# A change to a kernel

A Trainium2 kernel in Tile. Each change is traced through the code before it is run; then its result is given, and at the end why.

## The inputs

From the reference program:

~~~python
kernel_name = 'mk_gnn_resnorm_d1_gnn_128_55a191'
def setup_inputs(seed: int = 0):
    np.random.seed(seed)
    _w = jnp.asarray
    def _rec_inputs():
        import jax
        import jax.numpy as jnp
        _gk = jax.random.key(seed)
        x = -1.785e-05 + 0.08841 * jax.random.normal(jax.random.fold_in(_gk, 1), (50000, 128), jnp.float32)
        _s = jax.random.randint(jax.random.fold_in(_gk, 2), (400000,), 0, 50000, jnp.int32)
        _d = jax.random.randint(jax.random.fold_in(_gk, 3), (400000,), 0, 50000, jnp.int32)
        _loop = jnp.arange(50000, dtype=jnp.int32)
        src = jnp.concatenate([_s, _d, _loop])
        dst = jnp.concatenate([_d, _s, _loop])
        _o = jnp.argsort(dst, stable=True)
        src = src[_o]
        dst = dst[_o]
        edge_type_16 = jax.random.randint(jax.random.fold_in(_gk, 12), (850000,), 0, 16, jnp.int32)
        return x, src, dst, edge_type_16
    x, src, dst, edge_type_16 = _rec_inputs()
    def _L0_gnn_setup():
        import jax, jax.numpy as jnp
        import numpy as np
        N_ENT = 50000
        N_REL = 16
        N_BASES = 8
        H_DIM = 128
        N_EDGES = 800000
        def _rgcn_layer(h, src, dst, rel, basis, w_comp, loop_w, bias):
            W = jnp.einsum('rb,bio->rio', w_comp, basis)
            seg = dst.astype(jnp.int32) * N_REL + rel.astype(jnp.int32)
            agg = jax.ops.segment_sum(h[src], seg, num_segments=N_ENT * N_REL)
            agg = agg.reshape(N_ENT, N_REL, -1)
            msg = jnp.einsum('nri,rio->no', agg, W)
            out = msg + h @ loop_w + bias
            return jax.nn.relu(out)
        key = jax.random.key(seed)
        ks = jax.random.split(key, 12)
        s = 1.0 / np.sqrt(H_DIM)
        inp = {'entity_emb': jax.random.normal(ks[0], (N_ENT, H_DIM), jnp.float32) * s, 'basis1': jax.random.normal(ks[1], (N_BASES, H_DIM, H_DIM), jnp.float32) * s, 'w_comp1': jax.random.normal(ks[2], (N_REL, N_BASES), jnp.float32) * (1.0 / np.sqrt(N_BASES)), 'loop_w1': jax.random.normal(ks[3], (H_DIM, H_DIM), jnp.float32) * s, 'bias1': jnp.zeros((H_DIM,), jnp.float32), 'basis2': jax.random.normal(ks[4], (N_BASES, H_DIM, H_DIM), jnp.float32) * s, 'w_comp2': jax.random.normal(ks[5], (N_REL, N_BASES), jnp.float32) * (1.0 / np.sqrt(N_BASES)), 'loop_w2': jax.random.normal(ks[6], (H_DIM, H_DIM), jnp.float32) * s, 'bias2': jnp.zeros((H_DIM,), jnp.float32), 'src': jax.random.randint(ks[7], (N_EDGES,), 0, N_ENT, jnp.int32), 'dst': jax.random.randint(ks[8], (N_EDGES,), 0, N_ENT, jnp.int32), 'rel_type': jax.random.randint(ks[9], (N_EDGES,), 0, N_REL, jnp.int32)}
        return inp
    _L0_gnn_all = _L0_gnn_setup()
    _L0_gnn_in = {k: v for k, v in _L0_gnn_all.items() if k in ('basis1', 'w_comp1', 'loop_w1', 'bias1', 'basis2', 'w_comp2', 'loop_w2', 'bias2', )}
    del _L0_gnn_all
    return {
        "x": x,
        "src": src,
        "dst": dst,
        "edge_type_16": edge_type_16,
        "L0_gnn_basis1": _L0_gnn_in["basis1"],
        "L0_gnn_w_comp1": _L0_gnn_in["w_comp1"],
        "L0_gnn_loop_w1": _L0_gnn_in["loop_w1"],
        "L0_gnn_bias1": _L0_gnn_in["bias1"],
        "L0_gnn_basis2": _L0_gnn_in["basis2"],
        "L0_gnn_w_comp2": _L0_gnn_in["w_comp2"],
        "L0_gnn_loop_w2": _L0_gnn_in["loop_w2"],
        "L0_gnn_bias2": _L0_gnn_in["bias2"],
    }
~~~

## The kernel

This version passes the check below. Parts that the changes do not touch are left out, as marked.

~~~python
from contextlib import ExitStack
import concourse.bass as bass
import concourse.tile as tile
from concourse import mybir
from concourse._compat import with_exitstack
from concourse.bass import ds
F32 = mybir.dt.float32
I32 = mybir.dt.int32
BF16 = mybir.dt.bfloat16
U8 = mybir.dt.uint8
U16 = mybir.dt.uint16
AF = mybir.ActivationFunctionType
OP = mybir.AluOpType
AX = mybir.AxisListType
PSUM = bass.MemoryType.PSUM
DRAM = bass.MemoryType.DRAM
P = 128
EPR = 850000
ROW = 10
WN = 12
K = P // WN
S = K * WN
RUN = 672
HALF = K // 2
LIVE = HALF * P
BITS = 6
LK = 64
LBITS = 10
FETCH = 2
AT = 8
PER = 5
Q = AT // 2
BANK = 512
WEIGHTS = AT * PER * 8
BITS_AT_ONCE = BANK - WEIGHTS
RING = 6
J = 4
NEAR = 128
BATCH = 4
LAG = BATCH + 2
FIRST = 16
EPS = 1e-5
def divisor(n, most):
    return max(d for d in range(1, most + 1) if n % d == 0)
@with_exitstack
def tile_rgcn_resnorm(
    ctx: ExitStack,
    tc: tile.TileContext,
    x: bass.AP,
    edges: bass.AP,
    row_last: bass.AP,
    basis1: bass.AP,
    w_comp1: bass.AP,
    loop_w1: bass.AP,
    bias1: bass.AP,
    basis2: bass.AP,
    w_comp2: bass.AP,
    loop_w2: bass.AP,
    bias2: bass.AP,
    out: bass.AP,
):
    nc = tc.nc
    N, D = x.shape
    NR, NB = w_comp1.shape
    E = edges.shape[1] // 3
    R, M = -(-E // RUN), E - N
    C = -(-M // (K * P))
    NG = -(-R // P)
    GN, NGR = J * P, -(-N // (J * P))
    T = P // NR // 2
    ROWS = list(range(0, 2 * C, P)) if 2 * C <= P else [0, FIRST, *range(P - 8, 2 * C, P)]
    NP = NG * P * LIVE
    def needed(j):
        end = min(2 * C, ROWS[j + 1] if j + 1 < len(ROWS) else 2 * C) * LIVE
        return min(NG - 1, -(-(end + LIVE) * E // (M * RUN * P)) - 1) if j else 0
    assert D == P and N >= P and edges.shape[0] == 1 and AT * NR == P and PER * NB * WN <= BANK and 2 * K * NB + NB * NR + NR + 1 <= WEIGHTS and WN <= NR and T * J <= 2 * K and PER == HALF and S <= P and C >= 4 and M > 0 and N % C == 0 and N % J == 0 and J * D == BANK and C % BATCH == 1 and C > 4 * BATCH and RUN - LK // 2 == LIVE and 2 * C <= NG * P and N <= 1 << 16 and E % ROW == 0
    full, rest = divmod(N, P)
    U = divisor(full, 15)
    assert E < 1 << 24 and 2 * N < 1 << 24
    dram = ctx.enter_context(tc.tile_pool(name="dram", bufs=1, space=DRAM))
    H1 = dram.tile([N, D], F32, name="H1")
    FULL = dram.tile([2 * NP, 2], F32, name="FULL")
    NL = -(-(N + LK) // GN) * GN
    LREL = dram.tile([2 * NL, 1], I32, name="LREL")
    consts = ctx.enter_context(tc.tile_pool(name="consts", bufs=1))
    ps_c = ctx.enter_context(tc.tile_pool(name="ps_c", bufs=1, space=PSUM))
    col = consts.tile([P, P], F32, name="col")
    nc.gpsimd.iota(col, pattern=[[1, P]], base=0, channel_multiplier=0, allow_small_or_imprecise_dtypes=True)
    part = consts.tile([P, 1], F32, name="part")
    nc.gpsimd.iota(part, pattern=[[0, 1]], base=0, channel_multiplier=1, allow_small_or_imprecise_dtypes=True)
    ident = consts.tile([P, P], F32, name="ident")
    nc.vector.tensor_scalar(ident, col, part, None, op0=OP.is_equal)
    fixed = ps_c.tile([P, BANK], F32, name="fixed")
    table = fixed[:, 2 * K * NB : 2 * K * NB + NB * NR].rearrange("p (b r) -> p b r", b=NB)
    of_rel = fixed[:, WEIGHTS - NR - 1 : WEIGHTS]
    nc.vector.tensor_copy(of_rel, col[:, : NR + 1])
    grid = of_rel[:, :WN]
    eps = consts.tile([P, 1], F32, name="eps")
    nc.vector.memset(eps, EPS)
    warm = consts.tile([P, 1], F32, name="warm")
    nc.scalar.copy(warm, eps)
    COMP, BASIS, LOOP, BIAS = [], [], [], []
    def weighed():
        for n, (basis, w_comp, loop_w, bias) in enumerate(
            ((basis1, w_comp1, loop_w1, bias1), (basis2, w_comp2, loop_w2, bias2))
        ):
            bs = consts.tile([P, NB, D], F32, name=f"basis{n}")
            nc.scalar.dma_start(bs, basis.rearrange("b i o -> i b o"))
            BASIS.append(bs)
            wc = consts.tile([P, NR, NB], F32, name=f"comp{n}")
            nc.scalar.dma_start(
                wc, bass.AP(tensor=w_comp.tensor, offset=w_comp.offset, ap=[[0, P], [NB, NR], [1, NB]])
            )
            COMP.append(wc)
            lw = consts.tile([P, D], F32, name=f"loop{n}")
            nc.scalar.dma_start(lw, loop_w)
            LOOP.append(lw)
            b = consts.tile([P, D], F32, name=f"bias{n}")
            nc.scalar.dma_start(b, bass.AP(tensor=bias.tensor, offset=bias.offset, ap=[[0, P], [1, D]]))
            BIAS.append(b)
    ps_a = ctx.enter_context(tc.tile_pool(name="ps_a", bufs=2, space=PSUM))
    ps_o = ctx.enter_context(tc.tile_pool(name="ps_o", bufs=3, space=PSUM))
    ps_n = ctx.enter_context(tc.tile_pool(name="ps_n", bufs=2, space=PSUM))
    def gather(to, of, idx):
        return nc.gpsimd.indirect_dma_start(
            out=to, out_offset=None, in_=of, in_offset=bass.IndirectOffsetOnAxis(ap=idx, axis=0)
        )
    def turned(h, m, sb):
        tp = ps_o.tile([P, BANK], F32, name="po")
        nc.tensor.transpose(tp[:, :m], h, ident[:m, :m])
        hT = sb.tile([P, P], F32, name="hT")
        nc.scalar.copy(hT[:, :m], tp[:, :m])
        return hT[:, :m]
    def column(j, first, ap):
        return bass.AP(tensor=edges.tensor, offset=edges.offset + j * E + first, ap=ap)
    rows = [consts.tile([P, D], F32, name=f"g{i}") for i in range(RING * PER)]
    src = consts.tile([P, 2 * C * HALF], I32, name="src")
    key = consts.tile([P, 2 * C * HALF], U8, name="key")
    rel = consts.tile([P, 2 * C * HALF], U8, name="rel")
    node4 = consts.tile([P, C], F32, name="node4")
    which = consts.tile([P, C, J], U8, name="which")
    col4 = consts.tile([P, 2 * P], F32, name="col4")
    nc.gpsimd.iota(col4, pattern=[[J, 2 * P]], base=0, channel_multiplier=0, allow_small_or_imprecise_dtypes=True)
    first_of = consts.tile([1, C], F32, name="first_of")
    apart_by = consts.tile([P, 1], F32, name="apart_by")
    bad = consts.tile([1, 1], I32, name="bad")
    squares = consts.tile([P, NG], F32, name="squares")
    odd = consts.tile([P, 1], F32, name="odd")
    picked = consts.tile([P, 5 * NG + len(ROWS) + 2], F32, name="picked")
    ones = consts.tile([P, 1], F32, name="ones")
    place = consts.tile([P, RUN], F32, name="place")
    bit = fixed[:, WEIGHTS:].bitcast(I32)
    spread = [consts.tile([HALF, S], F32, name=f"spread{h}") for h in range(2)]
    within = consts.tile([P, 1], F32, name="within")
    odd_i = consts.tile([P, 1], I32, name="odd_i")
    nc.gpsimd.iota(odd_i, pattern=[[0, 1]], base=0, channel_multiplier=1)
    nc.vector.tensor_scalar(odd_i, odd_i, 1, None, op0=OP.bitwise_and)
    nc.vector.tensor_copy(odd, odd_i)
    nc.vector.tensor_scalar(apart_by, odd, float(NP), None, op0=OP.mult)
    nc.vector.memset(ones, 1.0)
    nc.gpsimd.iota(place, pattern=[[1, RUN]], base=0, channel_multiplier=0, allow_small_or_imprecise_dtypes=True)
    nc.vector.memset(squares, 0.0)
    nc.vector.memset(picked, 0.0)
    def set_up(pool):
        for h in range(2):
            nc.gpsimd.iota(
                spread[h],
                pattern=[[1, S]],
                base=-h * HALF * WN,
                channel_multiplier=-WN,
                allow_small_or_imprecise_dtypes=True,
            )
            ahead = pool.tile([HALF, S], F32, name="ahead")
            nc.vector.tensor_scalar(ahead, spread[h], 0.0, None, op0=OP.is_ge)
            nc.vector.scalar_tensor_tensor(spread[h], spread[h], float(WN), ahead, op0=OP.is_lt, op1=OP.mult)
        later = pool.tile([HALF, 1], F32, name="later")
        nc.vector.tensor_scalar(later, part[:HALF], float(HALF), None, op0=OP.add)
        po = ps_o.tile([P, BANK], F32, name="po")
        nc.tensor.matmul(po[:S, :1], spread[0], part[:HALF], start=True, stop=False)
        nc.tensor.matmul(po[:S, :1], spread[1], later, start=False, stop=True)
        nc.vector.scalar_tensor_tensor(within[:S], po[:S, :1], float(-WN), part[:S], op0=OP.mult, op1=OP.add)
        yield
        none = pool.tile([P, NL // P], I32, name="none")
        nc.vector.memset(none, 0)
        for h in range(2):
            nc.sync.dma_start(LREL[h * NL : (h + 1) * NL].rearrange("(p k) o -> p (k o)", p=P), none)
        yield
    def read(j, to, first, step, length, by=nc.sync):
        whole = max(0, min(P, (E - length - first) // step + 1))
        at = j * E + first
        if whole:
            by.dma_start(
                to[:whole], bass.AP(tensor=edges.tensor, offset=edges.offset + at, ap=[[step, whole], [1, length]])
            )
        for row in range(whole, P):
            left = min(E - first - row * step, length)
            if left > 0:
                by.dma_start(
                    to[row : row + 1, :left],
                    bass.AP(tensor=edges.tensor, offset=edges.offset + at + row * step, ap=[[left, 1], [1, left]]),
                )
    def closed_up(word, low, last, bits, wanted=None, within=None):
# ... lines 203 to 215 left out
    def runs(g, pool, asked):
        r0 = g * P
        m = min(P, R - r0)
        word = pool.tile([P, RUN], I32, name="word")
        d_i = pool.tile([P, RUN + 1], I32, name="d_i")
        r_i = pool.tile([P, RUN], I32, name="r_i")
# ... lines 222 to 229 left out
        s_i = pool.tile([P, RUN], I32, name="s_i")
# ... lines 231 to 237 left out
        first = pool.tile([P, 1], F32, name="run_first")
        nc.vector.tensor_copy(first, d_i[:, 0:1])
        k_f = pool.tile([P, RUN], F32, name="k_f")
        nc.vector.tensor_scalar(k_f, d_i[:, :RUN], first, None, op0=OP.subtract)
        filled = nc.scalar.copy(quarters[:, :, 3], r_i)
        loop = pool.tile([P, RUN], F32, name="loop_f")
        nc.vector.tensor_tensor(loop, d_i[:, 1:], d_i[:, :RUN], op=OP.subtract)
        nc.vector.scalar_tensor_tensor(quarters[:, :, 2], loop, 0.0, k_f, op0=OP.is_equal, op1=OP.mult)
        loops = pool.tile([P, 1], F32, name="loops")
        nc.vector.tensor_tensor(loops, d_i[:, RUN:], d_i[:, 0:1], op=OP.subtract)
        taken = pool.tile([P, 1], F32, name="taken")
        if ends:
            nc.vector.tensor_scalar(taken, part, float(m - 1), float(RUN), op0=OP.is_lt, op1=OP.mult)
            some = pool.tile([P, 1], F32, name="some")
# ... lines 252 to 258 left out
        to = pool.tile([P, 1], F32, name="to")
        nc.vector.scalar_tensor_tensor(to, part, float(RUN), first, op0=OP.mult, op1=OP.subtract)
        nc.vector.tensor_scalar(to, to, float(r0 * RUN), 0.0, op0=OP.add, op1=OP.max)
        to_i = pool.tile([P, 1], I32, name="to_i")
        nc.vector.scalar_tensor_tensor(to_i, to, float(NP - LIVE), apart_by, op0=OP.min, op1=OP.add)
        full = pool.tile([P, LIVE, 2], F32, name="full")
# ... lines 265 to 270 left out
        yield from closed_up(
            word, 16, RUN, BITS, within=None if g else pool.tile([P, RUN], I32, name="l_word")
        )
        real = pool.tile([P, LIVE], F32, name="real")
        nc.vector.tensor_scalar(real, place[:, :LIVE], taken, None, op0=OP.is_lt)
        nc.vector.tensor_tensor(full[:, :, 0], halves[:, :LIVE, 0], real, op=OP.mult)
        both = pool.tile([P, LIVE], F32, name="both")
# ... lines 278 to 307 left out
        before = [ROWS[j + 1] for j in range(len(ROWS) - 1) if needed(j) < g]
# ... lines 309 to 316 left out
    def loops_of(g, pool, m, d_i, k_f, r_i, loop, loops, asked):
        word = pool.tile([P, RUN], I32, name="l_word")
# ... lines 319 to 325 left out
        rel = pool.tile([P, LK], I32, name="l_rel")
# ... lines 327 to 329 left out
        to = pool.tile([P, 1], I32, name="l_to")
# ... lines 331 to 340 left out
    def rows_of(j, pool):
        r0 = ROWS[j]
        m = (ROWS[j + 1] if j + 1 < len(ROWS) else 2 * C) - r0
        parts = [pool.tile([P, LIVE, 2], F32, name=name) for name in ("full", "parts")]
# ... lines 345 to 351 left out
        srcf = pool.tile([P, LIVE], F32, name="both")
        nc.vector.tensor_tensor(srcf[:m], parts[0][:m, :, 0], parts[1][:m, :, 0], op=OP.add)
        node = pool.tile([P, RUN], I32, name="word")[:, :LIVE]
# ... lines 355 to 357 left out
        def put(of, to):
            at = to[:, r0 * HALF : (r0 + m) * HALF].rearrange("e (r k) -> e k r", k=HALF)
            for k0 in range(0, HALF, BANK // P):
                n = min(BANK // P, HALF - k0)
                tp = ps_a.tile([P, BANK], F32, name="pa")
                for k in range(n):
                    nc.tensor.transpose(
                        tp[:, k * P : k * P + m], of[:m, (k0 + k) * P : (k0 + k + 1) * P], ident[:m, :m]
                    )
                t = tp[:, : n * P].rearrange("e (k r) -> e k r", r=P)[:, :, :m]
                if to is src:
                    placed = nc.vector.tensor_scalar(at[:, k0 : k0 + n, :], t, float(N - 1), None, op0=OP.min)
                else:
                    placed = nc.scalar.copy(at[:, k0 : k0 + n, :], t)
            return placed
        placed = put(srcf, src)
        begin = pool.tile([P, HALF], F32, name="begin")
        tiles = halves[:m, :, 0].rearrange("p (k e) -> p k e", e=P)
        nc.vector.tensor_copy(begin[:m], tiles[:, :, 0])
        keyf = pool.tile([P, RUN], I32, name="l_word").bitcast(F32)[:, :LIVE]
# ... lines 378 to 383 left out
        if (r0 + m) * LIVE > M:
            last = pool.tile([P, 1], F32, name="last")
# ... lines 386 to 388 left out
            beyond = pool.tile([P, LIVE], F32, name="real")
# ... lines 390 to 393 left out
        relf = pool.tile([P, LIVE], F32, name="relf")
# ... lines 395 to 399 left out
        po = ps_o.tile([P, BANK], F32, name="po")
        nc.tensor.transpose(po[:HALF, :m], begin[:m], ident[:m, :m])
        offs = pool.tile([HALF, P], F32, name="offs")
        nc.scalar.copy(offs[:, :m], po[:HALF, :m])
# ... lines 404 to 407 left out
        po = ps_o.tile([P, BANK], F32, name="po")
        for h in range(2):
            nc.tensor.matmul(po[:S, :cs], spread[h], half[:, :, h], start=h == 0, stop=h == 1)
        at_i = pool.tile([P, P // 2], I32, name="at_i")
        nc.vector.tensor_scalar(at_i[:S, :cs], po[:S, :cs], within[:S], None, op0=OP.add)
        j_i = pool.tile([P, P // 2], I32, name="j_i")
# ... lines 414 to 433 left out
    def count_up(pool):
        last = 5 * NG + len(ROWS)
        off = pool.tile([1, C], F32, name="off_all")
        even = pool.tile([1, C], F32, name="even")
# ... lines 438 to 455 left out
        pick = pool.tile([P, 2], F32, name="pick")
        nc.vector.tensor_reduce(pick[:, 0:1], squares, AX.X, OP.add)
        nc.vector.tensor_reduce(pick[:, 1:2], picked, AX.X, OP.add)
        total = ps_o.tile([P, BANK], F32, name="po")
        nc.tensor.matmul(total[:1, :2], ones[:, 0:1], pick, start=True, stop=True)
        off = pool.tile([1, 2], F32, name="off2")
        nc.vector.tensor_scalar(off[:, 0:1], total[:1, 0:1], float(N), None, op0=OP.not_equal)
# ... lines 463 to 466 left out
    def normed(t, k, m, to, sb):
        st = sb.tile([P, k, 6], F32, name="st")
        mv = sb.tile([P, k, 2], F32, name="mv")
# ... lines 470 to 472 left out
        sd = sb.tile([P, k], F32, name="sd")
        nc.scalar.activation(sd[:m], mv[:m, :, 1], AF.Sqrt, bias=eps[:m])
        yield
        rs = sb.tile([P, k], F32, name="rs")
        nc.vector.reciprocal(rs[:m], sd[:m])
        nm = sb.tile([P, k], F32, name="nm")
# ... lines 479 to 482 left out
    def chunked():
        with (
            tc.tile_pool(name="pr", bufs=1) as pr,
            tc.tile_pool(name="hp", bufs=2) as hp,
            tc.tile_pool(name="sb", bufs=3) as sb,
        ):
            def ks(c):
                return min(K, -(-M // P) - c * K)
            ALONE, halves_of = C - BATCH - 1, [None]
            def nodes(g):
                return min(GN, N - g * GN) // J
            def first(g):
                return max(0, -(-(g * GN - NEAR) // (N // C)) - 1)
            def final(g):
                return min(C - 1, ((g + 1) * GN - 1 + NEAR) // (N // C))
            def of_group(of, g):
                return of[g * GN : g * GN + nodes(g) * J, :].rearrange("(p j) d -> p j d", j=J)
            def summed_over(kinds, k):
                terms = hp.tile([P, 2 * K, NB, NR], F32, name="terms", bufs=1)[:, :k]
                nc.vector.tensor_tensor(
                    terms,
                    kinds[:, :, None, :].to_broadcast([P, k, NB, NR]),
                    table[:, None, :, :].to_broadcast([P, k, NB, NR]),
                    op=OP.mult,
                )
                return terms
            def told_apart(of, by, width, c, name):
                k = sum(ks(i) for i in range(c, min(c + Q, C)))
                apart = hp.tile([P, Q * K, width], U8, name=name, bufs=1)[:, :k]
                nc.vector.tensor_tensor(
                    apart,
                    of[:, None, :width].to_broadcast([P, k, width]),
                    by[:, c * K : c * K + k, None].to_broadcast([P, k, width]),
                    op=OP.is_equal,
                )
                return apart
            def weights(c):
                if c % Q == 0:
                    kinds_of[0] = told_apart(of_rel, rel, NR, c, "kinds")
                at = c % Q * K
                k = ks(c) + (ks(c + 1) if c + 1 < C else 0)
                terms = summed_over(kinds_of[0][:, at : at + k], k)
                yield
                pm = fixed[:, : 2 * K * NB].rearrange("p (k b) -> p k b", b=NB)
                nc.vector.tensor_reduce(pm[:, :k], terms, AX.X, OP.add)
                weighed_for[c] = pm[:, :K]
                weighed_for[c + 1] = pm[:, K:]
                yield
            def loop_weights(g, n):
                few = min(T, NGR - g)
                which_rel = hp.tile([P, 2, T, J], I32, name="lrel", bufs=1)
                for h in range(2):
                    nc.sync.dma_start(
                        which_rel[:, h, :few, :],
                        bass.AP(
                            tensor=LREL.tensor,
                            offset=LREL.offset + h * NL + g * GN,
                            ap=[[J, P], [GN, few], [1, J]],
# ... lines 541 to 543 left out
                both = hp.tile([P, 2, T * J, NR], U8, name="both_kinds", bufs=1)
# ... lines 545 to 556 left out
                lw = hp.tile([P, T * J, NB], F32, name="lw")
                nc.vector.tensor_reduce(lw[:, : few * J], terms, AX.X, OP.add)
                yield lw.rearrange("p (t j) b -> p j t b", t=T)
            def from_itself(g, of, n):
                m = nodes(g)
                h = sb.tile([P, J, D], F32, name="h_own", bufs=1)
                nc.sync.dma_start(h[:m], of_group(of, g))
                if g % T == 0:
                    for some in loop_weights(g, n):
# ... lines 566 to 571 left out
                po = ps_o.tile([P, BANK], F32, name="po")
                for j in range(J):
                    nc.tensor.transpose(po[:, j * P : j * P + m], h[:m, j, :], ident[:m, :m])
                    if j % 2:
                        yield
                hT = sb.tile([P, J, P], F32, name="hT", bufs=2)
# ... lines 578 to 580 left out
                ls = sb.tile([P, J, D], F32, name="ls")
# ... lines 582 to 585 left out
                for j in range(J):
                    for b in range(0, NB, few):
                        hb = ps_o.tile([P, BANK], F32, name="po")
                        nc.tensor.matmul(
                            hb[:m],
                            hT[:, j, :m],
# ... lines 592 to 605 left out
            def slots(c, k, aT, n):
                ps = ps_o.tile([P, BANK], F32, name="po")
                for b in range(NB):
                    nc.tensor.matmul(
                        ps[: k * WN, :D], aT[:, b, : k * WN], BASIS[n][:, b, :], start=b == 0, stop=b == NB - 1
                    )
                if (c - ALONE) % 2 == 0:
                    halves_of[0] = pair_of_slots()
                to = halves_of[0][:, (c - ALONE) % 2]
                yield spread_out(c, to[:, None], ps[:, None, :D])[:, 0]
            def spread_out(c, to, of):
                k, pair = ks(c) * WN, of.shape[1]
                nc.vector.tensor_tensor(
                    to[:k],
                    of[:k, :, None, :].to_broadcast([k, pair, J, D]),
                    which[:k, c : c + pair, :, None].to_broadcast([k, pair, J, D]),
                    op=OP.mult,
                )
                return to
            def pair_of_slots():
                return sb.tile([P, 2, J, D], F32, name="slots", bufs=BATCH // 2)
            def slots_of_batch(c, aT, st, n):
                for _ in range(2):
                    yield
                ps = ps_o.tile([P, BANK], F32, name="po")
                for b in range(NB):
                    nc.tensor.matmul(
                        ps[:, : BATCH * S], BASIS[n][:, b, :], aT[:, b, :], start=b == 0, stop=b == NB - 1
                    )
                by_slot = sb.tile([P, BATCH * S], F32, name="by_slot", bufs=1)
# ... lines 636 to 638 left out
                po = ps_o.tile([P, BANK], F32, name="po")
                for q in range(BATCH):
                    nc.tensor.transpose(po[:S, q * P : (q + 1) * P], by_slot[:, q * S : (q + 1) * S], ident)
                    if q == 1:
                        yield
# ... lines 644 to 647 left out
            def masks_of(c):
# ... lines 649 to 651 left out
                own = sb.tile([P, 2, P], F32, name="own", bufs=2)[:k, : len(some)]
# ... lines 653 to 661 left out
            def to_nodes(c, n):
                k, ended = ks(c) * WN, []
                of = st.pop(c)
                for g, own in masks.pop(c):
                    m = nodes(g)
                    if c == first(g):
                        sums[g] = ps_n.tile([P, BANK], F32, name="pn")
                        if n:
                            xw = xws[g] = sb.tile([P, J, D], F32, name="xw", bufs=2)
                            nc.sync.dma_start(xw[:m], of_group(x, g))
                    nc.tensor.matmul(
                        sums[g],
                        own,
                        of[:k].rearrange("s j d -> s (j d)"),
                        start=c == first(g),
                        stop=c == final(g),
                    )
                    if c == first(g):
                        hT = hTs.pop(g)
                        for j in range(J):
                            nc.tensor.matmul(
                                sums[g][:m, j * D : (j + 1) * D], hT[:, j, :m], LOOP[n], start=False, stop=False
                            )
# ... lines 685 to 687 left out
            def finish(g, n):
                m = nodes(g)
                ls = lss.pop(g)[:m]
                total = sums.pop(g)[:m].rearrange("p (j d) -> p j d", j=J)
                nc.vector.tensor_tensor(total if n else ls, total, ls, op=OP.add)
                if n == 0:
                    yield
                    nc.scalar.activation(ls, ls, AF.Relu)
                    nc.sync.dma_start(of_group(H1, g), ls)
                else:
                    nc.vector.scalar_tensor_tensor(ls, total, 0.0, xws.pop(g)[:m], op0=OP.max, op1=OP.add)
                    yield
                    yield from normed(ls, J, m, ls, sb)
                    nc.sync.dma_start(of_group(out, g), ls)
                yield
            def done(steps):
                for _ in steps:
                    pass
            loaded, stored = [0], [1]
            rest_of_set_up = set_up(pr)
            next(rest_of_set_up)
            first_runs = runs(0, pr, lambda: 0)
            filled = next(first_runs)
            for _ in range(BITS + 2):
                next(first_runs)
            first_rows = rows_of(0, pr)
            next(first_rows)
            placed = next(first_rows)
            beginning = ExitStack()
            beginning.enter_context(tc.issue_after(placed.ins))
            with tc.issue_after(filled.ins):
                weighed()
            done(rest_of_set_up)
            done(first_rows)
            ready = [0]
            def later_rows():
                g = 0
                for j in range(1, len(ROWS)):
                    while g < needed(j):
                        g += 1
                        yield from runs(g, pr, lambda: loaded[0])
                        stored[0] = g + 1
                    yield from rows_of(j, pr)
                    ready[0] = j
                while g < NG - 1:
                    g += 1
                    yield from runs(g, pr, lambda: loaded[0])
                    stored[0] = g + 1
            coming = later_rows()
            ordered = ExitStack()
            ordered.enter_context(tc.manual_schedule(engines={mybir.EngineType.PE, mybir.EngineType.Pool, mybir.EngineType.DVE, mybir.EngineType.Activation}))
            for n, of in enumerate((x, H1)):
                weighed_for, kinds_of, own_of = {}, [None], [None]
                aTs, st, hots, masks, sums, lss, xws, hTs, lws, ending = {}, {}, {}, {}, {}, {}, {}, {}, [], []
                by = hp.tile([P, NB + 1, D], F32, name="by", bufs=1)
                def hot_of(c):
                    pm = weighed_for.pop(c)
                    if c % Q == 0:
                        own_of[0] = told_apart(grid, key, WN, c, "own")
                    own = own_of[0][:, c % Q * K :]
                    hot = hp.tile([P, K, NB, WN], F32, name="hot", bufs=3)
                    nc.vector.tensor_tensor(
                        hot[:, : ks(c)],
                        pm[:, : ks(c), :, None].to_broadcast([P, ks(c), NB, WN]),
                        own[:, : ks(c), None, :].to_broadcast([P, ks(c), NB, WN]),
                        op=OP.mult,
                    )
                    return hot
                def sum_up(c):
                    at = c % BATCH * S
                    for st[c] in slots(c, ks(c), aTs[c // BATCH][:, :, at : at + S], n):
                        yield
                def added_in(c):
                    if c < ALONE:
                        return [c - LAG] if c >= LAG else []
                    at = ALONE - LAG + 2 * (c - ALONE)
                    return list(range(at, min(at + 2, C)))
                def own_of_all():
                    for g in range(NGR):
                        while now[0] < min(first(g) + LAG - 5, C - LAG - 2):
                            yield
                        if n == 0 and g % T == 0:
                            end = min(N, (g + T) * GN)
                            while stored[0] < min(NG, -(-(end + NEAR) * E // (N * RUN * P))):
                                next(coming)
                            loaded[0] = end
                        yield from from_itself(g, of, n)
                        made[0] = g + 1
                def add(c):
                    for g in to_nodes(c, n):
                        assert made[0] > g
                        ending.append(finish(g, n))
                def beside(t, c, owning, summing, weighing):
                    if c % 2 == 0 and t in (2, 5):
                        next(weighing, None)
                    if t in (0, 5, 7) or c >= ALONE - 3 and t in (2, 9):
                        next(owning, None)
                    if c < ALONE:
                        if t in (1, 3, 6, 9):
                            next(summing, None)
                    elif c == ALONE:
                        for _ in range(2):
                            next(summing, None)
                    elif t == (1 if c == C - 1 else 2):
                        done(summing)
                    if t in (2, 6, 9) and ending:
                        if next(ending[0], 0) == 0:
                            ending.pop(0)
                    if t == (4 if c == C - 1 else 5 if c == ALONE else 8):
                        for one in added_in(c):
                            add(one)
                tiles = -(-M // P)
                def row_of(t):
                    turn, k = divmod(n * tiles + t, RING * PER)
                    return rows[k if turn % 2 == 0 else k // K * K + K - 1 - k % K]
                def fetch(some):
                    for t in some:
                        if t < tiles:
                            gather(row_of(t), of, src[:, t : t + 1])
                now, made = [0], [0]
                owning = own_of_all()
                for c in range(C):
                    now[0] = c
                    if n == 0 and c:
                        next(coming, None)
                        while ready[0] + 1 < len(ROWS) and 2 * min(C, c + FETCH + 3) > ROWS[ready[0] + 1]:
                            next(coming)
                    if c == 0:
                        fetch(range(RING * PER))
                        nc.vector.tensor_copy(table, COMP[n].rearrange("p r b -> p b r"))
                        weighing = weights(0)
                        done(weighing)
                        hots[0] = hot_of(0)
                        hots[1] = hot_of(1)
                        if n == 0:
                            for _ in range(LBITS + 3):
                                next(first_runs)
                    if c % 2 == 0 and c + 2 < C:
                        weighing = weights(c + 2)
                    hot = hots.pop(c)
                    if c % BATCH == 0:
                        aTs[c // BATCH] = hp.tile([P, NB, BATCH * S], F32, name="aT")
                    aT, place_of = aTs[c // BATCH], c % BATCH * S
                    if c > ALONE:
                        done(summing)
                        summing = sum_up(c - 1)
                    elif c % BATCH == 0:
                        summing = slots_of_batch(c - BATCH, aTs[c // BATCH - 1], st, n) if c else iter(())
                    for k in range(0, K, PER):
                        m = min(PER, ks(c) - k)
                        if m > 0:
                            pa = ps_a.tile([P, BANK], F32, name="pa")
                        for i in range(PER):
                            if i < m:
                                nc.tensor.matmul(
                                    pa[:, i * NB * WN : (i + 1) * NB * WN],
                                    row_of(c * K + k + i),
                                    hot[:, k + i].rearrange("e b w -> e (b w)"),
                                    start=True,
                                    stop=True,
                                )
                            if i == m - 1:
                                if k + PER == K or m < PER:
                                    at = c * K + RING * PER
                                    fetch(range(at, at + K))
                                if n == 0 and c == 0 and k + PER == K:
                                    done(first_runs)
                                nc.scalar.copy(
                                    aT[:, :, place_of + k * WN : place_of + (k + m) * WN].rearrange(
                                        "d b (i w) -> d i b w", w=WN
                                    ),
                                    pa[:, : m * NB * WN].rearrange("d (i b w) -> d i b w", i=m, w=WN),
                                )
                            beside(k + i, c, owning, summing, weighing)
                    if c + 2 < C:
                        hots[c + 2] = hot_of(c + 2)
                    for one in added_in(c + 1) if c + 1 < C else ():
                        masks[one] = masks_of(one)
                    if n == 0 and c == 3:
                        beginning.close()
                    if n == 0 and c == C - 1:
                        done(coming)
                        count_up(pr)
                done(owning)
                for one in added_in(C):
                    masks[one] = masks_of(one)
                    if one == C - 1:
                        done(sum_up(one))
                    add(one)
                for each in ending:
                    done(each)
            ordered.close()
    def summed():
        L1 = dram.tile([N, D], F32, name="L1")
        L2 = dram.tile([N, D], F32, name="L2")
        with tc.tile_pool(name="io", bufs=2) as io, tc.tile_pool(name="sbf", bufs=2) as sb:
            before = io.tile([P, P], F32, name="before", bufs=1)
            nc.vector.tensor_scalar(before, col, part, None, op0=OP.is_lt)
            def components(rl, p, n):
                hot = sb.tile([P, ROW, NR], F32, name="hot")
                nc.vector.tensor_tensor(
                    hot[:p],
                    col[:p, None, :NR].to_broadcast([p, ROW, NR]),
                    rl[:, :, None].to_broadcast([p, ROW, NR]),
                    op=OP.is_equal,
                )
                each = sb.tile([P, ROW, NB, NR], F32, name="each", bufs=1)
                nc.vector.tensor_tensor(
                    each[:p],
                    hot[:p, :, None, :].to_broadcast([p, ROW, NB, NR]),
                    COMP[n].rearrange("p r b -> p b r")[:p, None, :, :].to_broadcast([p, ROW, NB, NR]),
                    op=OP.mult,
                )
                comp = sb.tile([P, ROW, NB], F32, name="comp")
                nc.vector.tensor_reduce(comp[:p], each[:p], AX.X, OP.add)
                return comp[:p]
            def load(of, n0, k, m, name):
                t = io.tile([P, U, D], F32, name=name)
                nc.sync.dma_start(t[:m, :k, :], of[ds(n0, k * m), :].rearrange("(j p) d -> p j d", p=m))
                return t
            def looped(h, n, L, m, n0):
                op = ps_n.tile([P, BANK], F32, name="pn")[:, :D]
                nc.tensor.matmul(op[:m], turned(h, m, sb), LOOP[n], start=True, stop=True)
                s = sb.tile([P, D], F32, name="sl")
                nc.vector.tensor_add(s[:m], op[:m], BIAS[n][:m])
                nc.sync.dma_start(L[ds(n0, m), :], s[:m])
            def hidden_looped(s, xt, m, n0):
                t = sb.tile([P, D], F32, name="tf")
                nc.scalar.activation(t[:m], s, AF.Relu)
                nc.sync.dma_start(H1[ds(n0, m), :], t[:m])
                looped(t[:m], 1, L2, m, n0)
            def norm(s, xt, m, n0):
                t = sb.tile([P, D], F32, name="tf")
                nc.vector.scalar_tensor_tensor(t[:m], s, 0.0, xt, op0=OP.max, op1=OP.add)
                for _ in normed(t[:m, None, :], 1, m, t[:m, None, :], sb):
                    pass
                nc.sync.dma_start(out[ds(n0, m), :], t[:m])
            def nodes(of, then, also=None):
                def body(n0, k, m):
                    ht = load(of, n0, k, m, "ht")
                    xt = load(also, n0, k, m, "xf") if also is not None else None
                    for j in range(k):
                        then(ht[:m, j, :], xt[:m, j, :] if xt is not None else None, m, n0 + j * m)
                with tc.For_i(0, full // U, 1) as i:
                    body(i * (U * P), U, P)
                if rest:
                    body(full * P, 1, rest)
            def added(h, n, L):
                def block(r0, p):
                    raw = io.tile([P, 3, ROW], I32, name="raw_f")
# ... lines 938 to 942 left out
                    sr = io.tile([P, ROW], I32, name="sr_f")
                    nc.vector.tensor_copy(sr[:p], raw[:p, 0, :])
                    to = io.tile([P, ROW], I32, name="to_f")
                    nc.vector.tensor_copy(to[:p], raw[:p, 1, :])
                    tf = io.tile([P, ROW], F32, name="tf_f")
                    nc.vector.tensor_copy(tf[:p], raw[:p, 1, :])
                    comp = components(raw[:p, 2, :], p, n)
                    for e in range(ROW):
                        g = sb.tile([P, D], F32, name="g_f")
                        gather(g[:p], h, sr[:p, e : e + 1])
                        gT = turned(g[:p], p, sb)
                        msg = sb.tile([P, D], F32, name="msg")
                        for b in range(NB):
                            if b % (BANK // D) == 0:
                                mb = ps_a.tile([P, BANK], F32, name="pa")
                                nc.tensor.matmul(
                                    mb[:p, :BANK],
                                    gT,
# ... lines 961 to 963 left out
                                )
                            of = mb[:p, b % (BANK // D) * D : (b % (BANK // D) + 1) * D]
                            by = comp[:, e, b : b + 1]
                            if b == 0:
                                nc.vector.tensor_scalar(msg[:p], of, by, None, op0=OP.mult)
                            else:
                                nc.vector.scalar_tensor_tensor(msg[:p], of, by, msg[:p], op0=OP.mult, op1=OP.add)
                        at = tf[:p, e : e + 1]
                        tp = ps_o.tile([P, BANK], F32, name="po")
                        nc.tensor.transpose(tp[:p, :p], at.to_broadcast([p, p]), ident[:p, :p])
                        same = sb.tile([P, P], F32, name="same")
                        nc.vector.tensor_scalar(same[:p, :p], tp[:p, :p], at, None, op0=OP.is_equal)
                        scr = sb.tile([P, P], F32, name="scr_f")
                        nb = sb.tile([P, 1], F32, name="nb")
# ... lines 978 to 980 left out
                        late = sb.tile([P, 1], F32, name="late")
                        nc.vector.tensor_scalar(late[:p], nb[:p], 0.0, float(N), op0=OP.is_gt, op1=OP.mult)
                        write = sb.tile([P, 1], I32, name="write")
                        nc.vector.tensor_add(write[:p], late[:p], at)
                        op = ps_n.tile([P, BANK], F32, name="pn")[:, :D]
                        nc.tensor.matmul(op[:p], same[:p, :p], msg[:p], start=True, stop=True)
                        old = sb.tile([P, D], F32, name="old")
                        gather(old[:p], L, to[:p, e : e + 1])
                        new = sb.tile([P, D], F32, name="new")
                        nc.vector.tensor_add(new[:p], op[:p], old[:p])
# ... lines 991 to 1011 left out
_BASIS = ["basis1", "w_comp1", "loop_w1", "bias1", "basis2", "w_comp2", "loop_w2", "bias2"]
def build(arrays):
    import concourse.bacc as _bacc
    nc = _bacc.Bacc("TRN2", target_bir_lowering=False, num_devices=1)
    args = [
        nc.dram_tensor(name, a.shape, mybir.dt.from_np(a.dtype), kind="ExternalInput").ap()
        for name, a in arrays.items()
    ]
    args.append(nc.dram_tensor("out_0_dram", arrays["in_x_dram"].shape, F32, kind="ExternalOutput").ap())
    with tile.TileContext(nc) as tc:
        tile_rgcn_resnorm(tc, *args)
    return nc
def laid_out(inputs):
    import numpy as np
    src, dst, rel = (np.asarray(inputs[k]).reshape(-1, EPR) for k in ("src", "dst", "edge_type_16"))
    arrays = {
        "x": np.asarray(inputs["x"]),
        "edges": np.concatenate([src, dst, rel], axis=1),
        "row_last": dst[:, -1],
    } | {k: np.asarray(inputs[f"L0_gnn_{k}"]) for k in _BASIS}
    return {f"in_{k}_dram": np.ascontiguousarray(a) for k, a in arrays.items()}
def kernel(**inputs):
    from concourse.bass_utils import run_bass_kernel_spmd as _run
    arrays = laid_out(inputs)
    nc = build(arrays)
    r = _run(nc, [arrays], core_ids=[0])
    return r.results[0]["out_0_dram"]
~~~

## The check

Each version is built for the chip and then run in the instruction-level simulator with its race detector on. The run must end, and the outputs must be finite and agree with the reference within bounds. A version can fail by a data race, a semaphore race, a deadlock, NaN or inf, wrong values, a read of memory that it has not written, or a refusal by the build. The simulator fills memory that was never written with NaN and refuses most reads of bytes that still belong to an earlier tile. Tile gives a tile its slot at its first write; tiles of one tag take their slots in the order in which the code first writes them, while other ready work may be reordered; a deadlock over slots is found when the kernel is built.

## Change 1, to the kernel above

~~~diff
--- before.py
+++ after.py
@@ -118,6 +118,7 @@
             b = consts.tile([P, D], F32, name=f"bias{n}")
             nc.scalar.dma_start(b, bass.AP(tensor=bias.tensor, offset=bias.offset, ap=[[0, P], [1, D]]))
             BIAS.append(b)
+    LANDED = mybir.DependencyInfo(mybir.DependencyClass.Sync, mybir.DependencyReason.DATA)
     ps_a = ctx.enter_context(tc.tile_pool(name="ps_a", bufs=2, space=PSUM))
     ps_o = ctx.enter_context(tc.tile_pool(name="ps_o", bufs=3, space=PSUM))
     ps_n = ctx.enter_context(tc.tile_pool(name="ps_n", bufs=2, space=PSUM))
@@ -780,7 +781,7 @@
                 def beside(t, c, owning, summing, weighing):
                     if c % 2 == 0 and t in (2, 5):
                         next(weighing, None)
-                    if t in (0, 5, 7) or c >= ALONE - 3 and t in (2, 9):
+                    if t in (4, 9) or c >= ALONE - 3 and t in (0, 2, 7):
                         next(owning, None)
                     if c < ALONE:
                         if t in (1, 3, 6, 9):
@@ -803,7 +804,8 @@
                 def fetch(some):
                     for t in some:
                         if t < tiles:
-                            gather(row_of(t), of, src[:, t : t + 1])
+                            fetched[t] = gather(row_of(t), of, src[:, t : t + 1]).ins
+                fetched = {}
                 now, made = [0], [0]
                 owning = own_of_all()
                 for c in range(C):
@@ -839,13 +841,17 @@
                             pa = ps_a.tile([P, BANK], F32, name="pa")
                         for i in range(PER):
                             if i < m:
-                                nc.tensor.matmul(
+                                product = nc.tensor.matmul(
                                     pa[:, i * NB * WN : (i + 1) * NB * WN],
                                     row_of(c * K + k + i),
                                     hot[:, k + i].rearrange("e b w -> e (b w)"),
                                     start=True,
                                     stop=True,
                                 )
+                                if i == m - 2:
+                                    tc.add_manual_dep(
+                                        product.ins, fetched[c * K + k + m - 1].name, LANDED, reason="five at once"
+                                    )
                             if i == m - 1:
                                 if k + PER == K or m < PER:
                                     at = c * K + RING * PER
~~~

### Trace

1. Hunks in order.
 - `LANDED` is a Sync/DATA dependency record; it touches no memory.
 - `beside` calls `next(owning)` at t 4 and 9 instead of 0, 5, 7. From `c >= ALONE - 3` it adds 0, 2, 7 instead of 2, 9. This moves tags `po`, `hT`, `ls`, `lw`, `h_own`.
 - `fetch` stores each gather's `.ins` in `fetched`, a dict created anew per layer.
 - The matmul at `i == m - 2` gets a manual dependency on the gather for tile `c * K + k + m - 1`.

2. Constants. K = 10, S = 120, PER = 5, M = 800000, C = 625, tiles = 6250, so `ks(c)` is 10 everywhere and m is always 5. ALONE = 620, LAG = 6, NGR = 98, GN = 512, N // C = 80.

3. Is every key present in `fetched`? At c = 0, `fetch(range(30))` stores 0..29; lookups there are 4 and 9. The end of chunk c stores 10c+30..10c+39, used in chunk c+3. Middle: chunk 300 looks up 3004 and 3009, stored at the end of chunk 297. Last: chunk 624 looks up 6244 and 6249, stored at the end of 621. `if t < tiles` drops only 6250 and above. Layer 1 starts a fresh dict and refills it before its first matmul. No KeyError.

4. Can the new edge form a cycle? Gather 10c+4 overwrites a row read in chunk c-3 and is issued after those matmuls. The next matmul, i = 4, reads this same gather's row through `row_of(c * K + k + i)`, so it already waits for that gather. The edge moves an existing wait one matmul earlier. Between the two matmuls there is only `beside(3...)` or `beside(8...)`. t = 3 advances `summing`; t = 8 runs `add`, which uses rows from `own` and `slots`. Nothing the gather needs is produced there. The matmul is taken as the waiter, since the name given is that of the earlier instruction. Acyclic in that reading.

5. Ring rows under the serpentine `row_of`: tiles 0..9 of a turn occupy one ten-row block, reversed on odd turns. A refill of that block is issued after the chunk's last matmul. The access-derived waits remain; the manual edge removes none. The gather's completion is a DMA completion, and the Trainium skill's DMA page says only the full count of 16 means the data landed; Tile generates that wait.

6. Does `owning` still meet `assert made[0] > g`? Group g starts when `now >= first(g) + 1`, and `add(first(g))` runs at t = 8 of chunk first(g)+6. For g = 0: chunks 1..5 give 10 calls, and t = 4 of chunk 6 gives the eleventh. Formerly there were 18. So g = 0 must have its `hTs` entry within these eleven calls, for `hTs.pop(g)`; the assertion is checked only for the groups that `to_nodes` returns. Printed yields: two in the transposes, `yield lw...` in `loop_weights` if it is forwarded. The rest lie in left-out lines of `loop_weights` and `from_itself`. The printed lines show no excess, but the margin cannot be confirmed.

7. Steady state: a group spans 6.4 chunks, about 12.8 calls against 19 before. g = 1: first = 4, deadline chunk 10; calls from chunk 1 through that point number 19 for both groups. g = 2: first = 11, may start from 12, deadline chunk 17 at t = 8, at most 11 calls. A plain group with few hidden yields fits.

8. The end: g = 96 has first 612, starts at 613, deadline 618: 8 + 5 + 4 = 17 calls. g = 97 has first 619, gate 617, and is needed in chunk 622. Calls from 617 to there: 25 + 4 = 29, shared with what remains of g = 96. The last chunks keep five calls each, as before.

9. `po` has three slots. Does a longer-held transpose tile starve others? `from_itself` holds one from its first transposes over two yields, now up to ten t positions. A batch of `summing` takes two `po` tiles in four chunks, so it alone never asks for the third slot beyond the held one. `rows_of` between chunks can add tiles; its yields are partly left out. The former schedule could likewise straddle the boundary, from t = 5 to the next t = 0, so that is not a new shape, though alignments change.

10. Order of `beside(4)` and `beside(9)`: they follow the aT copy at i = 4, and `owning` precedes `ending` there. `hTs` and `lss` entries are made by `from_itself` before `made` rises, so the assertion guards `lss.pop(g)`, and a missing `hTs` entry would raise at `hTs.pop(g)` itself. No read can precede its write silently.

11. Weighing: the dependency only strengthens order. The riskiest change is the thinner `owning` supply, whose failure would be the assertion (or a KeyError at `hTs.pop(g)`) at build, which the left-out lines decide. On the printed lines, a pass is forecast, with that build refusal as the main alternative.

Verdict before the run: it passes the check (chance of passing: 64 in 100).

### Result

The version deadlocked.

~~~text
DeadlockException: Deadlock detected!
Tile h_own_1079 (needed by I-1080, InstDMACopy from kernel.py::564) is waiting for a slot of tag 'h_own' (without tag= or offset=, a tile's tag is its name) of pool 'sb' (bufs=1); all of that tag's slots are held by h_own_548.
Tile xw_44434 (needed by I-44435, InstDMACopy from kernel.py::672) is waiting for a slot of tag 'xw' (without tag= or offset=, a tile's tag is its name) of pool 'sb' (bufs=2); all of that tag's slots are held by xw_43705, xw_43964.
Tile r_i_3329 (needed by I-3332, InstDMACopy from kernel.py::193) is waiting for a slot of tag 'r_i' (without tag= or offset=, a tile's tag is its name) of pool 'pr' (bufs=1); all of that tag's slots are held by r_i_760.
Tile d_i_3328 (needed by I-3330, InstDMACopy from kernel.py::193) is waiting for a slot of tag 'd_i' (without tag= or offset=, a tile's tag is its name) of pool 'pr' (bufs=1); all of that tag's slots are held by d_i_759.
Tile s_i_3333 (needed by I-3334, InstDMACopy from kernel.py::193) is waiting for a slot of tag 's_i' (without tag= or offset=, a tile's tag is its name) of pool 'pr' (bufs=1); all of that tag's slots are held by s_i_764.
Tile word_758 (needed by I-762, InstDMACopy from kernel.py::193) is waiting for a slot of tag 'word' (without tag= or offset=, a tile's tag is its name) of pool 'pr' (bufs=1); all of that tag's slots are held by word_598.
Tile pa_675 (needed by I-676, InstMatmult from kernel.py::844) is waiting for a slot of tag 'pa' (without tag= or offset=, a tile's tag is its name) of pool 'ps_a' (bufs=2); all of that tag's slots are held by pa_660, pa_666.
Tile terms_611 (needed by I-612, InstTensorTensor from kernel.py::503) is waiting for a slot of tag 'terms' (without tag= or offset=, a tile's tag is its name) of pool 'hp' (bufs=1); all of that tag's slots are held by terms_606.
If the tiles on a line above must be live at the same time, raise bufs= for their tag or give some of them another tag.
[cut]
~~~

## Trying a fix

The deciding line names `terms`: terms_611, needed by I-612 at `summed_over`, waits while terms_606 holds the only slot. `weights` fills `terms` at t = 2 of an even chunk and reduces it at t = 5. `loop_weights` takes the same tag. Group 0 starts at chunk 1, so its calls are t = 4, t = 9, then t = 4 of chunk 2; counting ids suggests the last wants terms_611. DVE order is fixed by `manual_schedule`: the new fill precedes the reduce that frees terms_606. The changed `t in (4, 9)` set this off; t = 0, 5, 7 avoided the gap. The other printed tags likely queue behind DVE; the message is cut. The reduce must precede t = 4. A second `terms` slot would cost 10240 bytes per partition; moving the reduce costs none.

~~~diff
--- before.py
+++ after.py
@@ -780,5 +780,5 @@
                         ending.append(finish(g, n))
                 def beside(t, c, owning, summing, weighing):
-                    if c % 2 == 0 and t in (2, 5):
+                    if c % 2 == 0 and t in (2, 3):
                         next(weighing, None)
                     if t in (4, 9) or c >= ALONE - 3 and t in (0, 2, 7):
~~~

Each even chunk then fills and reduces `terms` at t = 2 and 3, before `owning` runs at 4. `pm` is still written after the previous pair's `hot_of` reads and before its own. The build traced every chunk, so `assert made[0] > g` held. If `loop_weights` keeps `terms` over a hidden yield, the span is likely 4 to 9, clear of 2 and 3. A hidden `po` deadlock or a wrong direction of the manual dependency remains the main risk; a pass is likelier. Chance of passing: 77 in 100.

The patched version passed the check.

The run confirms the order for the check; it was not run on a chip. The patch cures the fault, keeps change 1, and gives up two positions between write and reduce. "The reduce must precede t = 4" is too strong: writing after t = 4 and reducing before t = 9 would also serve. From chunk 617, `owning` at t = 2 still falls between; no loop weights should remain there. The hidden-yield span was a guess at left-out lines: a span from t = 9 of an odd chunk to t = 4 of the next would have enclosed t = 2 and 3.

## Why change 1 failed

A tag with `bufs=1` allows its next write only after the last read of the tile before it. `manual_schedule` includes DVE, so the vector work keeps its written order, and a write placed ahead of that read waits for a slot that only an instruction behind it can free. The rule comes from the code and the message. Before the change, `beside` advanced `weighing` ahead of `owning` at t = 5, so the reduce came first.

On a chip. The build stops while the instructions are being ordered, so no program exists and nothing reaches a chip.

The trace in hindsight. Step 9 asked about a starved slot only for `po`, and step 10 compared `owning` only with `ending`. No step set t = 4 against `t in (2, 5)`; step 1 left `terms` out of the tags moved. The assumption was that fewer `owning` calls could only make it late. The printed `bufs=1`, the `yield` between write and reduce in `weights`, `assert ... T * J <= 2 * K` (16 against 20) and DVE in `manual_schedule` pointed to the conflict. The line in which `loop_weights` takes its `terms` tile is left out; its printed reduce of `terms` and the message's line in `summed_over` suggest it.

In the earlier kernel the late `owning` call at t = 2 did lie inside the interval, but only from chunk 617; T = 4, and group 96, the last multiple of four, starts at 613. The same holds for the patched version.

Steps 6 to 8 count the calls between gate and deadline correctly. The assertion feared in step 11 did not fire: `xw_44434` shows that tracing had gone on past it into layer 1, and the patched version keeps `(4, 9)`.

To carry over. When a generator's calls move among others under a manual schedule, list every tag that two generators share, and check that no call writes it while all of its slots hold tiles whose last read stands later in the fixed order. With one slot, no call that writes the tag may fall between the other generator's write and its last read, where the new write and that read stand in the same engine's fixed order.
